# A change to a kernel

A Trainium2 kernel in raw Bass. Each change is traced through the code before it is run; then its result is given, and at the end why.

## The inputs

From the reference program:

~~~python
kernel_name = 'mk_adaln_ffn_d2_seqx_r8_b0f2a8'
~~~

The reference program's inputs, by name, type and shape:

~~~text
x: float32 [128, 32, 512]
itok_B_0_15: int32 [128]
itok_B_0_30: int32 [128]
L0_cond_weights: float32 [16, 32, 32]
L0_ffn_W_base: float32 [512, 512]
L0_ffn_b_base: float32 [512]
L0_ffn_enc0: float32 [32, 512]
L0_ffn_enc1: float32 [8, 512]
L0_ffn_coefs0: float32 [3, 512, 32]
L0_ffn_coefs1: float32 [3, 512, 8]
L0_ffn_mask0: bool [3, 512, 32]
L0_ffn_mask1: bool [3, 512, 8]
L1_cond_weights: float32 [32, 32, 32]
L1_ffn_kernel: bool [512, 512]
L1_ffn_scale: float32 []
~~~

## The kernel

This version passes the check below.

~~~python
from contextlib import ExitStack
import numpy as np
import concourse.bass as bass
from concourse import mybir
from concourse.bass import IndirectOffsetOnAxis
P = 128
SAMPLES, C, T = 128, 32, 512
PER_TILE = P // C
TILES = SAMPLES // PER_TILE
CHUNKS = T // P
KINDS0, KINDS1 = 16, 32
EXPERTS, R0, R1 = 3, 32, 8
R = R0 + R1
HALF = T // 2 + 1
SCALING = 16.0 / 32.0
LAYERS = 2
RING = 3
FIRST_MIX = 2
MIDDLE = TILES - 2
def fourier_basis():
    t = np.arange(HALF, dtype=np.float64)
    f = np.empty((T, HALF), np.float64)
    f[0] = 1.0 / np.sqrt(T)
    for k in range(1, (T - 1) // 2 + 1):
        angle = 2.0 * np.pi * ((k * t) % T) / T
        f[2 * k - 1] = np.sqrt(2.0 / T) * np.cos(angle)
        f[2 * k] = np.sqrt(2.0 / T) * np.sin(angle)
        f[2 * k, t * 2 % T == 0] = 0.0
    f[T - 1] = np.where(t % 2 == 0, 1.0, -1.0) / np.sqrt(T)
    return np.ascontiguousarray(f.reshape(P, CHUNKS // 2, 2, HALF).transpose(2, 0, 1, 3).astype(np.float32))
def build(nc, x, kind0, kind1, mix0, w_base, b_base, enc0, enc1, coefs0, coefs1, mask0, mask1,
          mix1, sign_bits, scale, basis, out):
    f32, f32r, u8 = mybir.dt.float32, mybir.dt.float32r, mybir.dt.uint8
    i32, u32 = mybir.dt.int32, mybir.dt.uint32
    ALU, ACT = mybir.AluOpType, mybir.ActivationFunctionType
    bf16 = mybir.dt.bfloat16
    x_tiles = x.rearrange("(n s) c t -> n (s c) t", s=PER_TILE)
    out_tiles = out.rearrange("(n s) c t -> n (s c) t", s=PER_TILE)
    mix_rows = [mix.rearrange("k c d -> (k c) d") for mix in (mix0, mix1)]
    ctx = ExitStack()
    with ctx:
        def sb(name, shape, dt):
            return ctx.enter_context(nc.sbuf_tensor(name, shape, dt))
        def bank(name):
            return ctx.enter_context(nc.psum_tensor(name, [P, T], f32))
        def sem(name):
            return ctx.enter_context(nc.semaphore(name))
        kinds = sb("kinds", [P, LAYERS, SAMPLES], i32)
        channel = sb("channel", [P, 1], i32)
        partition = sb("partition", [P, 1], i32)
        row_of = sb("row_of", [P, TILES, LAYERS], i32)
        row_now = sb("row_now", [P, RING, LAYERS], i32)
        gathered = sb("gathered", [P, RING, LAYERS, C], f32)
        blocks = sb("blocks", [P, RING, LAYERS, P], f32)
        idle = sb("idle", [P, T], bf16)
        w_sb = sb("w_sb", [P, CHUNKS, T], f32)
        basis_sb = sb("basis_sb", [P, 2, CHUNKS // 2, HALF], f32)
        coefs_sb = sb("coefs_sb", [P, EXPERTS, CHUNKS * R], f32)
        masks_sb = sb("masks_sb", [P, EXPERTS, CHUNKS * R], u8)
        masked = sb("masked", [P, EXPERTS, CHUNKS * R], f32)
        pair = sb("pair", [P, CHUNKS * R], f32)
        decode = sb("decode", [P, CHUNKS, P], f32)
        enc_sb = sb("enc_sb", [P, T], f32)
        odd_part = sb("odd_part", [P, HALF], f32)
        mirrored = sb("mirrored", [P, HALF], f32)
        constant2 = sb("constant2", [P, 1], f32)
        spectrum = sb("spectrum", [P, T], f32)
        bits_sb = sb("bits_sb", [P, CHUNKS, T], u8)
        a_high = sb("a_high", [P, CHUNKS, T], f32r)
        a_low = sb("a_low", [P, CHUNKS, T], f32r)
        b_sign = sb("b_sign", [P, CHUNKS, T], f32r)
        ident = sb("ident", [P, P], f32)
        bias = sb("bias", [P, T], f32)
        scale_sb = sb("scale_sb", [P, 1], f32)
        warm = sb("warm", [P, 1], f32)
        x_in = sb("x_in", [P, RING, T], f32)
        x1 = sb("x1", [P, RING, T], f32)
        y0_high = sb("y0_high", [P, T], f32r)
        y0_low = sb("y0_low", [P, T], f32r)
        y1_high = sb("y1_high", [P, T], f32r)
        y1_low = sb("y1_low", [P, T], f32r)
        y0_ps, y1_ps, f0_ps, f1_ps = bank("y0_ps"), bank("y1_ps"), bank("f0_ps"), bank("f1_ps")
        a_ps = [bank(f"a_ps{k}") for k in range(CHUNKS)]
        halves = [slice(half * T // 2, (half + 1) * T // 2) for half in range(2)]
        end_ps = [a_ps[half][:, 0:T // 2] for half in range(2)]
        odd_ps, even_ps = y1_ps[:, 0:HALF], f1_ps[:, 0:HALF]
        kinds_loaded, partition_ready, channel_ready, row_of_ready = sem("partition_ready"), sem("kinds_loaded"), sem("channel_ready"), sem("row_of_ready")
        blocks_zero, idle_zero = sem("blocks_zero"), sem("idle_zero")
        w_loaded = [sem(f"w_loaded{half}") for half in range(2)]
        basis_loaded = [sem(f"basis_loaded{parity}") for parity in range(2)]
        coefs_loaded, masks_loaded = sem("coefs_loaded"), sem("masks_loaded")
        enc_loaded, bits_loaded, bias_loaded, scale_loaded = (
            sem("enc_loaded"), sem("bits_loaded"), sem("bias_loaded"), sem("scale_loaded"))
        ident_zero, ident_ready = sem("ident_zero"), sem("ident_ready")
        masked_ready, pair_ready, decode_ready = sem("masked_ready"), sem("pair_ready"), sem("decode_ready")
        enc_zero, decode_zero = sem("enc_zero"), sem("decode_zero")
        odd_done, even_done, odd_ready = sem("odd_done"), sem("even_done"), sem("odd_ready")
        constant_ready, mirrored_ready, spectrum_ready = sem("constant_ready"), sem("mirrored_ready"), sem("spectrum_ready")
        a_done, a_high_ready, a_low_ready, b_ready = sem("a_done"), sem("a_high_ready"), sem("a_low_ready"), sem("b_ready")
        x_loaded = [sem(f"x_loaded{s}") for s in range(RING)]
        stored = [sem(f"stored{s}") for s in range(RING)]
        rows_gathered = [sem(f"rows_gathered{s}") for s in range(RING)]
        rows_named = sem("rows_named")
        expanded = sem("expanded")
        ended = sem("ended")
        biased = sem("biased")
        mixed0, y0_high_ready, y0_low_ready, fed0, x1_ready = (
            sem("mixed0"), sem("y0_high_ready"), sem("y0_low_ready"), sem("fed0"), sem("x1_ready"))
        mixed1, y1_high_ready, y1_low_ready, fed1, out_ready = (
            sem("mixed1"), sem("y1_high_ready"), sem("y1_low_ready"), sem("fed1"), sem("out_ready"))
        block = ctx.enter_context(nc.Block())
        def load_w(queue, half):
            part = slice(half * T // 2, (half + 1) * T // 2)
            queue.dma_start(w_sb[:, :, part], w_base.rearrange("(c p) d -> p c d", p=P)[:, :, part]).then_inc(w_loaded[half], 16)
        @block.sync
        def _(sp):
            sp.dma_start(kinds[:, 0, :], kind0.partition_broadcast(P)).then_inc(kinds_loaded, 16)
            load_w(sp, 0)
            sp.dma_start(coefs_sb[:, :, CHUNKS * R0:], coefs1.rearrange("e (p q) r -> p e (q r)", q=CHUNKS)).then_inc(coefs_loaded, 16)
            sp.dma_start(basis_sb[:, 1], basis[1]).then_inc(basis_loaded[1], 16)
            sp.wait_ge(enc_zero, 1)
            sp.dma_start(enc_sb[0:R0, :], enc0).then_inc(enc_loaded, 16)
            sp.dma_start(enc_sb[R0:R, :], enc1).then_inc(enc_loaded, 16)
            sp.dma_start(bias[:, :], b_base.partition_broadcast(P)).then_inc(bias_loaded, 16)
            sp.dma_start(x_in[:, 1, :], x_tiles[1]).then_inc(x_loaded[1], 16)
            sp.dma_start(bits_sb[:, :, :], sign_bits.rearrange("(c p) f -> p c f", p=P)).then_inc(bits_loaded, 16)
            sp.dma_start(scale_sb[:, :], scale.partition_broadcast(P)).then_inc(scale_loaded, 16)
            sp.dma_start(x_in[:, 2, :], x_tiles[2]).then_inc(x_loaded[2], 16)
            def load(tile, slot):
                sp.wait_ge(mixed0, tile - RING + 1)
                sp.wait_ge(biased, tile - RING + 1)
                sp.dma_start(x_in[:, slot, :], x_tiles[bass.ds(tile, 1)].rearrange("a p t -> (a p) t")
                             ).then_inc(x_loaded[slot], 16)
            def store(tile, slot):
                sp.wait_ge(out_ready, tile + 1)
                sp.dma_start(out_tiles[bass.ds(tile, 1)].rearrange("a p t -> (a p) t"), x1[:, slot, :]
                             ).then_inc(stored[slot], 16)
            looped = (TILES - RING) // RING * RING
            with sp.Fori(0, looped, RING) as base:
                for u in range(RING):
                    load(base + u + RING, u)
                    store(base + u, u)
            for tile in range(looped, TILES - 1):
                if tile + RING < TILES:
                    load(tile + RING, tile % RING)
                store(tile, tile % RING)
            for half, columns in enumerate(halves):
                sp.wait_ge(out_ready, TILES + half)
                sp.dma_start(out_tiles[TILES - 1][:, columns], x1[:, (TILES - 1) % RING, columns]).then_inc(ended, 16)
            for slot in range(RING):
                sp.wait_ge(stored[slot], 16 * len(range(slot, TILES - 1, RING)))
            sp.wait_ge(ended, 32)
        @block.gpsimd
        def _(pool):
            pool.dma_start(masks_sb[:, :, 0:CHUNKS * R0], mask0.rearrange("e (p q) r -> p e (q r)", q=CHUNKS)).then_inc(masks_loaded, 16)
            pool.dma_start(masks_sb[:, :, CHUNKS * R0:], mask1.rearrange("e (p q) r -> p e (q r)", q=CHUNKS)).then_inc(masks_loaded, 16)
            nc.gpsimd.iota(partition[:, :], pattern=[[0, 1]], base=0, channel_multiplier=1).then_inc(partition_ready, 1)
            nc.gpsimd.memset(ident[:, :], 0.0).then_inc(ident_zero, 1)
            pool.wait_ge(ident_zero, 1)
            nc.gpsimd.affine_select(out=ident[:, :], in_=ident[:, :], compare_op=ALU.not_equal, fill=1.0, base=0,
                                    pattern=[[-1, P]], channel_multiplier=1).then_inc(ident_ready, 1)
            nc.gpsimd.memset(enc_sb[:, :], 0.0).then_inc(enc_zero, 1)
            def gather(rows, slot):
                for layer in range(LAYERS):
                    nc.gpsimd.indirect_dma_start(gathered[:, slot, layer, :], None, mix_rows[layer],
                                                 IndirectOffsetOnAxis(rows[:, layer:layer + 1].bitcast(u32), 0)
                                                 ).then_inc(rows_gathered[slot], 16)
            def add_bias(slot, turn):
                pool.wait_ge(x_loaded[slot], 16 * turn + 16)
                nc.gpsimd.tensor_tensor(out=x1[:, slot, :], in0=x_in[:, slot, :], in1=bias[:, :],
                                        op=ALU.add).then_inc(biased, 1)
            def name_rows(tile, slot):
                nc.gpsimd.tensor_copy(row_now[:, slot, :], row_of[:, bass.ds(tile, 1), :].rearrange("p a l -> p (a l)")
                                      ).then_inc(rows_named, 1)
            def prepare(tile, slot, turn, recycled=True, more=True):
                if more:
                    pool.wait_ge(expanded, PER_TILE * (tile + 1))
                    name_rows(tile + RING, slot)
                    pool.wait_ge(rows_named, tile + 1)
                if recycled:
                    pool.wait_ge(stored[slot], 16 * turn)
                add_bias(slot, turn)
                if more:
                    gather(row_now[:, slot, :], slot)
            pool.wait_ge(row_of_ready, PER_TILE)
            gather(row_of[:, 0, :], 0)
            for slot in range(1, RING):
                gather(row_of[:, slot, :], slot)
            pool.wait_ge(bias_loaded, 16)
            for slot in range(RING):
                prepare(slot, slot, 0, recycled=False)
            with pool.Fori(1, TILES // RING - 1) as turn:
                for slot in range(RING):
                    prepare(turn * RING + slot, slot, turn)
            for tile in range((TILES // RING - 1) * RING, TILES):
                prepare(tile, tile % RING, tile // RING, more=(tile + RING < TILES))
        @block.scalar
        def _(act):
            act.dma_start(kinds[:, 1, :], kind1.partition_broadcast(P)).then_inc(kinds_loaded, 16)
            act.dma_start(coefs_sb[:, :, 0:CHUNKS * R0], coefs0.rearrange("e (p q) r -> p e (q r)", q=CHUNKS)).then_inc(coefs_loaded, 16)
            act.dma_start(basis_sb[:, 0], basis[0]).then_inc(basis_loaded[0], 16)
            act.dma_start(x_in[:, 0, :], x_tiles[0]).then_inc(x_loaded[0], 16)
            load_w(act, 1)
            act.wait_ge(idle_zero, 1)
            nc.scalar.activation(warm[:, :], idle[:, 0:1], ACT.Copy)
            def expand(slot, turn):
                act.wait_ge(rows_gathered[slot], 16 * LAYERS * (turn + 1))
                for j in range(PER_TILE):
                    part = slice(j * C, (j + 1) * C)
                    nc.scalar.activation(blocks[part, slot, :, part], gathered[part, slot, :, :], ACT.Copy).then_inc(expanded, 1)
            act.wait_ge(odd_done, 1)
            nc.scalar.activation(odd_part[:, :], odd_ps, ACT.Copy, scale=SCALING).then_inc(odd_ready, 1)
            act.wait_ge(blocks_zero, 1)
            expand(0, 0)
            def high0(count):
                act.wait_ge(mixed0, count)
                nc.scalar.activation(y0_high[:, :], y0_ps[:, :], ACT.Copy).then_inc(y0_high_ready, 1)
            def high1(count):
                act.wait_ge(mixed1, count)
                nc.scalar.activation(y1_high[:, :], y1_ps[:, :], ACT.Copy).then_inc(y1_high_ready, 1)
            for k in range(CHUNKS):
                if k == FIRST_MIX:
                    high0(1)
                act.wait_ge(a_done, k + 1)
                nc.scalar.activation(a_high[:, k, :], a_ps[k][:, :], ACT.Copy).then_inc(a_high_ready, 1)
            expand(1, 0)
            expand(2, 0)
            high0(2)
            with act.Fori(0, MIDDLE // RING - 1) as turn:
                for u in range(RING):
                    high1(turn * RING + u + 1)
                    expand(u, turn + 1)
                    high0(turn * RING + u + 3)
            for tile in range(MIDDLE - RING, MIDDLE):
                high1(tile + 1)
                if tile + RING < TILES:
                    expand(tile % RING, tile // RING + 1)
                high0(tile + 3)
            high1(TILES - 1)
            high1(TILES)
        @block.vector
        def _(dve):
            nc.vector.memset(idle[:, :], 0.0).then_inc(idle_zero, 1)
            nc.vector.memset(blocks[:, :, :, :], 0.0).then_inc(blocks_zero, 1)
            nc.vector.memset(decode[:, :, :], 0.0).then_inc(decode_zero, 1)
            dve.wait_ge(partition_ready, 1)
            nc.vector.tensor_scalar(channel[:, :], partition[:, :], C - 1, None, ALU.bitwise_and).then_inc(channel_ready, 1)
            dve.wait_ge(channel_ready, 1)
            dve.wait_ge(kinds_loaded, 16 * LAYERS)
            for j in range(PER_TILE):
                part = slice(j * C, (j + 1) * C)
                nc.vector.tensor_scalar(row_of[part, :, :].rearrange("p n l -> p l n"), kinds[part, :, j::PER_TILE], float(C), channel[part, :],
                                        ALU.mult, ALU.add).then_inc(row_of_ready, 1)
            dve.wait_ge(coefs_loaded, 32)
            dve.wait_ge(masks_loaded, 32)
            nc.vector.tensor_tensor(out=masked[:, :, :], in0=coefs_sb[:, :, :], in1=masks_sb[:, :, :], op=ALU.mult).then_inc(masked_ready, 1)
            dve.wait_ge(masked_ready, 1)
            nc.vector.tensor_tensor(out=pair[:, :], in0=masked[:, 0, :], in1=masked[:, 1, :], op=ALU.add).then_inc(pair_ready, 1)
            dve.wait_ge(pair_ready, 1)
            dve.wait_ge(decode_zero, 1)
            for first, rank, at in ((0, R0, 0), (CHUNKS * R0, R1, R0)):
                part = slice(first, first + CHUNKS * rank)
                nc.vector.tensor_tensor(out=decode[:, :, at:at + rank], in0=pair[:, part].rearrange("p (q r) -> p q r", r=rank),
                                        in1=masked[:, 2, part].rearrange("p (q r) -> p q r", r=rank), op=ALU.add).then_inc(decode_ready, 1)
            dve.wait_ge(odd_ready, 1)
            nc.vector.tensor_scalar(constant2[:, :], odd_part[:, 0:1], 2.0, None, ALU.mult).then_inc(constant_ready, 1)
            dve.wait_ge(constant_ready, 1)
            nc.vector.tensor_scalar(mirrored[:, :], odd_part[:, :], -1.0, constant2[:, :], ALU.mult, ALU.add).then_inc(mirrored_ready, 1)
            dve.wait_ge(mirrored_ready, 1)
            dve.wait_ge(even_done, 1)
            nc.vector.scalar_tensor_tensor(out=spectrum[:, 0:HALF], in0=even_ps, scalar=SCALING, in1=odd_part[:, :],
                                           op0=ALU.mult, op1=ALU.add).then_inc(spectrum_ready, 1)
            nc.vector.scalar_tensor_tensor(out=spectrum[:, T - 1:HALF - 1:-1], in0=even_ps[:, 1:HALF - 1], scalar=SCALING,
                                           in1=mirrored[:, 1:HALF - 1], op0=ALU.mult, op1=ALU.add).then_inc(spectrum_ready, 1)
            def low0(count):
                dve.wait_ge(y0_high_ready, count)
                nc.vector.tensor_tensor(out=y0_low[:, :], in0=y0_ps[:, :], in1=y0_high[:, :].bitcast(f32),
                                        op=ALU.subtract).then_inc(y0_low_ready, 1)
            def low1(count):
                dve.wait_ge(y1_high_ready, count)
                nc.vector.tensor_tensor(out=y1_low[:, :], in0=y1_ps[:, :], in1=y1_high[:, :].bitcast(f32),
                                        op=ALU.subtract).then_inc(y1_low_ready, 1)
            def residual0(slot, count):
                dve.wait_ge(biased, count)
                dve.wait_ge(fed0, count)
                nc.vector.tensor_tensor(out=x1[:, slot, :], in0=f0_ps[:, :], in1=x1[:, slot, :],
                                        op=ALU.add).then_inc(x1_ready, 1)
            def residual1(slot, count):
                dve.wait_ge(fed1, count)
                nc.vector.scalar_tensor_tensor(out=x1[:, slot, :], in0=f1_ps[:, :], scalar=scale_sb[:, 0:1],
                                               in1=x1[:, slot, :], op0=ALU.mult, op1=ALU.add).then_inc(out_ready, 1)
            for k in range(CHUNKS):
                if k == FIRST_MIX:
                    low0(1)
                dve.wait_ge(a_high_ready, k + 1)
                nc.vector.tensor_tensor(out=a_low[:, k, :], in0=a_ps[k][:, :], in1=a_high[:, k, :].bitcast(f32),
                                        op=ALU.subtract).then_inc(a_low_ready, 1)
            residual0(0, 1)
            dve.wait_ge(bits_loaded, 16)
            nc.vector.tensor_scalar(b_sign[:, :, :], bits_sb[:, :, :], 2.0, -1.0, ALU.mult, ALU.add).then_inc(b_ready, 1)
            low0(2)
            dve.wait_ge(scale_loaded, 16)
            with dve.Fori(1, 1 + MIDDLE, RING) as base:
                for u in range(RING):
                    low1(base + u)
                    residual0((1 + u) % RING, base + u + 1)
                    low0(base + u + 2)
                    residual1(u, base + u)
            low1(TILES - 1)
            residual0((TILES - 1) % RING, TILES)
            dve.wait_ge(fed1, TILES - 1)
            low1(TILES)
            residual1((TILES - 2) % RING, TILES - 1)
            for half, columns in enumerate(halves):
                dve.wait_ge(fed1, TILES + half)
                nc.vector.scalar_tensor_tensor(out=x1[:, (TILES - 1) % RING, columns], in0=end_ps[half], scalar=scale_sb[:, 0:1],
                                               in1=x1[:, (TILES - 1) % RING, columns], op0=ALU.mult, op1=ALU.add).then_inc(out_ready, 1)
        @block.tensor
        def _(pe):
            pe.wait_ge(idle_zero, 1)
            def warm_up(count):
                for _ in range(count):
                    nc.tensor.matmul(f0_ps[:, :], idle[:, 0:P], idle[:, :], start=True, stop=True)
            def turn_w(half):
                pe.wait_ge(w_loaded[half], 16)
                for k in (2 * half, 2 * half + 1):
                    for c in range(CHUNKS):
                        nc.tensor.matmul(a_ps[k][:, c * P:(c + 1) * P], w_sb[:, c, k * P:(k + 1) * P], ident[:, :],
                                         start=(c == 0), stop=False, is_transpose=True, skip_group_check=True)
            warm_up(10)
            pe.wait_ge(ident_ready, 1)
            turn_w(0)
            warm_up(2)
            pe.wait_ge(decode_ready, 2)
            for parity, to, done in ((0, odd_ps, odd_done), (1, even_ps, even_done)):
                pe.wait_ge(basis_loaded[parity], 16)
                for n in range(CHUNKS // 2):
                    last = nc.tensor.matmul(to, decode[:, 2 * n + parity, :], basis_sb[:, parity, n, :],
                                            start=(n == 0), stop=(n == CHUNKS // 2 - 1))
                last.then_inc(done, 1)
            def mix(to, of, slot, layer):
                for k in range(CHUNKS):
                    last = nc.tensor.matmul(to[:, k * P:(k + 1) * P], of[:, k * P:(k + 1) * P],
                                            blocks[:, slot, layer, :], start=True, stop=True)
                return last
            def mix0_tile(tile, slot, turn):
                pe.wait_ge(x_loaded[slot], 16 * turn + 16)
                pe.wait_ge(expanded, PER_TILE * (tile + 1))
                mix(y0_ps, x_in[:, slot, :], slot, 0).then_inc(mixed0, 1)
            def mix1_tile(tile, slot):
                pe.wait_ge(x1_ready, tile + 1)
                mix(y1_ps, x1[:, slot, :], slot, 1).then_inc(mixed1, 1)
            def feed0(count, first=False):
                pe.wait_ge(y0_high_ready, count)
                def high(k):
                    if first:
                        pe.wait_ge(a_low_ready, k + 1)
                    for a in (a_high, a_low):
                        last = nc.tensor.matmul(f0_ps[:, :], y0_high[:, k * P:(k + 1) * P], a[:, k, :],
                                                start=(k == 0 and a is a_high), stop=(k == CHUNKS - 1 and a is a_low))
                    return last
                for k in range(CHUNKS - 1):
                    high(k)
                pe.wait_ge(y0_low_ready, count)
                if first:
                    pe.wait_ge(a_high_ready, CHUNKS)
                for k in range(CHUNKS):
                    nc.tensor.matmul(f0_ps[:, :], y0_low[:, k * P:(k + 1) * P], a_high[:, k, :], start=False, stop=False)
                high(CHUNKS - 1).then_inc(fed0, 1)
            def feed1_high(count, to=f1_ps[:, :], columns=slice(0, T)):
                pe.wait_ge(y1_high_ready, count)
                for k in range(CHUNKS):
                    nc.tensor.matmul(to, y1_high[:, k * P:(k + 1) * P], b_sign[:, k, columns], start=(k == 0), stop=False)
            def feed1_low(count, to=f1_ps[:, :], columns=slice(0, T)):
                pe.wait_ge(y1_low_ready, count)
                for k in range(CHUNKS):
                    last = nc.tensor.matmul(to, y1_low[:, k * P:(k + 1) * P], b_sign[:, k, columns],
                                            start=False, stop=(k == CHUNKS - 1))
                last.then_inc(fed1, 1)
            turn_w(1)
            pe.wait_ge(enc_loaded, 32)
            pe.wait_ge(spectrum_ready, 2)
            for k in range(CHUNKS):
                if k == FIRST_MIX:
                    mix0_tile(0, 0, 0)
                nc.tensor.matmul(a_ps[k][:, :], enc_sb[:, k * P:(k + 1) * P], spectrum[:, :],
                                 start=False, stop=True, skip_group_check=True).then_inc(a_done, 1)
            feed0(1, first=True)
            mix0_tile(1, 1, 0)
            def step(tile, u, turn, first=False):
                mix1_tile(tile - 1, u % RING)
                feed0(tile + 1)
                mix0_tile(tile + 1, (u + 2) % RING, turn)
                if first:
                    pe.wait_ge(b_ready, 1)
                else:
                    pe.wait_ge(out_ready, tile - 1)
                feed1_high(tile)
                feed1_low(tile)
            for u in range(RING):
                step(1 + u, u, (2 + u) // RING, first=(u == 0))
            with pe.Fori(1, MIDDLE // RING) as turn:
                for u in range(RING):
                    step(turn * RING + 1 + u, u, turn + (2 + u) // RING)
            mix1_tile(TILES - 2, (TILES - 2) % RING)
            feed0(TILES)
            pe.wait_ge(out_ready, TILES - 2)
            feed1_high(TILES - 1)
            mix1_tile(TILES - 1, (TILES - 1) % RING)
            feed1_low(TILES - 1)
            for half in range(2):
                feed1_high(TILES, end_ps[half], halves[half])
            for half in range(2):
                feed1_low(TILES, end_ps[half], halves[half])
INPUTS = ["x", "itok_B_0_15", "itok_B_0_30", "L0_cond_weights", "L0_ffn_W_base", "L0_ffn_b_base", "L0_ffn_enc0",
          "L0_ffn_enc1", "L0_ffn_coefs0", "L0_ffn_coefs1", "L0_ffn_mask0", "L0_ffn_mask1", "L1_cond_weights",
          "L1_ffn_kernel", "L1_ffn_scale"]
def kernel(**inputs):
    import concourse.bacc as bacc
    from concourse.bass_utils import run_bass_kernel_spmd
    nc = bacc.Bacc("TRN2", target_bir_lowering=False, num_devices=1)
    arrays = {name: np.ascontiguousarray(inputs[name]) for name in INPUTS}
    arrays["fourier_basis"] = fourier_basis()
    args = [nc.dram_tensor(f"in_{name}", a.shape, mybir.dt.from_np(a.dtype), kind="ExternalInput").ap()
            for name, a in arrays.items()]
    out = nc.dram_tensor("out_x", (SAMPLES, C, T), mybir.dt.float32, kind="ExternalOutput").ap()
    build(nc, *args, out)
    result = run_bass_kernel_spmd(nc, [{f"in_{name}": a for name, a in arrays.items()}], core_ids=[0])
    return result.results[0]["out_x"]
~~~

## The check

Each version is built for the chip and then run in the instruction-level simulator with its race detector on. The run must end, and the outputs must be finite and agree with the reference within bounds. A version can fail by a data race, a semaphore race, a deadlock, NaN or inf, wrong values, a read of memory that it has not written, or a refusal by the build. The simulator fills memory that was never written with NaN and refuses most reads of bytes that still belong to an earlier tile.

## Change 1, to the kernel above

~~~diff
--- before.py
+++ after.py
@@ -15,7 +15,7 @@
 SCALING = 16.0 / 32.0
 LAYERS = 2
 RING = 3
-FIRST_MIX = 2
+FIRST_MIX = 3
 MIDDLE = TILES - 2
 def fourier_basis():
     t = np.arange(HALF, dtype=np.float64)
@@ -61,10 +61,13 @@
         pair = sb("pair", [P, CHUNKS * R], f32)
         decode = sb("decode", [P, CHUNKS, P], f32)
         enc_sb = sb("enc_sb", [P, T], f32)
+        enc_halves = sb("enc_halves", [P, T], f32r)
         odd_part = sb("odd_part", [P, HALF], f32)
         mirrored = sb("mirrored", [P, HALF], f32)
         constant2 = sb("constant2", [P, 1], f32)
         spectrum = sb("spectrum", [P, T], f32)
+        spectrum_high = sb("spectrum_high", [P, T], f32r)
+        spectrum_low = sb("spectrum_low", [P, T], f32r)
         bits_sb = sb("bits_sb", [P, CHUNKS, T], u8)
         a_high = sb("a_high", [P, CHUNKS, T], f32r)
         a_low = sb("a_low", [P, CHUNKS, T], f32r)
@@ -83,8 +86,10 @@
         a_ps = [bank(f"a_ps{k}") for k in range(CHUNKS)]
         halves = [slice(half * T // 2, (half + 1) * T // 2) for half in range(2)]
         end_ps = [a_ps[half][:, 0:T // 2] for half in range(2)]
+        mirror_halves = [slice(0, HALF), slice(HALF, T)]
         odd_ps, even_ps = y1_ps[:, 0:HALF], f1_ps[:, 0:HALF]
-        kinds_loaded, partition_ready, channel_ready, row_of_ready = sem("partition_ready"), sem("kinds_loaded"), sem("channel_ready"), sem("row_of_ready")
+        kinds_loaded, partition_ready, channel_ready, row_of_ready = (
+            sem("kinds_loaded"), sem("partition_ready"), sem("channel_ready"), sem("row_of_ready"))
         blocks_zero, idle_zero = sem("blocks_zero"), sem("idle_zero")
         w_loaded = [sem(f"w_loaded{half}") for half in range(2)]
         basis_loaded = [sem(f"basis_loaded{parity}") for parity in range(2)]
@@ -96,6 +101,8 @@
         enc_zero, decode_zero = sem("enc_zero"), sem("decode_zero")
         odd_done, even_done, odd_ready = sem("odd_done"), sem("even_done"), sem("odd_ready")
         constant_ready, mirrored_ready, spectrum_ready = sem("constant_ready"), sem("mirrored_ready"), sem("spectrum_ready")
+        enc_high_ready, enc_halves_ready = sem("enc_high_ready"), sem("enc_halves_ready")
+        spectrum_high_ready, spectrum_low_ready = sem("spectrum_high_ready"), sem("spectrum_low_ready")
         a_done, a_high_ready, a_low_ready, b_ready = sem("a_done"), sem("a_high_ready"), sem("a_low_ready"), sem("b_ready")
         x_loaded = [sem(f"x_loaded{s}") for s in range(RING)]
         stored = [sem(f"stored{s}") for s in range(RING)]
@@ -112,6 +119,9 @@
         def load_w(queue, half):
             part = slice(half * T // 2, (half + 1) * T // 2)
             queue.dma_start(w_sb[:, :, part], w_base.rearrange("(c p) d -> p c d", p=P)[:, :, part]).then_inc(w_loaded[half], 16)
+        def load_enc(queue, row):
+            queue.dma_start(enc_sb[row:row + R0, :], enc0).then_inc(enc_loaded, 16)
+            queue.dma_start(enc_sb[row + R0:row + R, :], enc1).then_inc(enc_loaded, 16)
         @block.sync
         def _(sp):
             sp.dma_start(kinds[:, 0, :], kind0.partition_broadcast(P)).then_inc(kinds_loaded, 16)
@@ -119,8 +129,7 @@
             sp.dma_start(coefs_sb[:, :, CHUNKS * R0:], coefs1.rearrange("e (p q) r -> p e (q r)", q=CHUNKS)).then_inc(coefs_loaded, 16)
             sp.dma_start(basis_sb[:, 1], basis[1]).then_inc(basis_loaded[1], 16)
             sp.wait_ge(enc_zero, 1)
-            sp.dma_start(enc_sb[0:R0, :], enc0).then_inc(enc_loaded, 16)
-            sp.dma_start(enc_sb[R0:R, :], enc1).then_inc(enc_loaded, 16)
+            load_enc(sp, 0)
             sp.dma_start(bias[:, :], b_base.partition_broadcast(P)).then_inc(bias_loaded, 16)
             sp.dma_start(x_in[:, 1, :], x_tiles[1]).then_inc(x_loaded[1], 16)
             sp.dma_start(bits_sb[:, :, :], sign_bits.rearrange("(c p) f -> p c f", p=P)).then_inc(bits_loaded, 16)
@@ -200,16 +209,23 @@
             act.dma_start(coefs_sb[:, :, 0:CHUNKS * R0], coefs0.rearrange("e (p q) r -> p e (q r)", q=CHUNKS)).then_inc(coefs_loaded, 16)
             act.dma_start(basis_sb[:, 0], basis[0]).then_inc(basis_loaded[0], 16)
             act.dma_start(x_in[:, 0, :], x_tiles[0]).then_inc(x_loaded[0], 16)
-            load_w(act, 1)
             act.wait_ge(idle_zero, 1)
             nc.scalar.activation(warm[:, :], idle[:, 0:1], ACT.Copy)
+            act.wait_ge(enc_zero, 1)
+            load_enc(act, P // 2)
+            load_w(act, 1)
             def expand(slot, turn):
                 act.wait_ge(rows_gathered[slot], 16 * LAYERS * (turn + 1))
                 for j in range(PER_TILE):
                     part = slice(j * C, (j + 1) * C)
                     nc.scalar.activation(blocks[part, slot, :, part], gathered[part, slot, :, :], ACT.Copy).then_inc(expanded, 1)
+            act.wait_ge(enc_loaded, 64)
+            nc.scalar.activation(enc_halves[:, :], enc_sb[:, :], ACT.Copy).then_inc(enc_high_ready, 1)
             act.wait_ge(odd_done, 1)
             nc.scalar.activation(odd_part[:, :], odd_ps, ACT.Copy, scale=SCALING).then_inc(odd_ready, 1)
+            for n, columns in enumerate(mirror_halves):
+                act.wait_ge(spectrum_ready, n + 1)
+                nc.scalar.activation(spectrum_high[:, columns], spectrum[:, columns], ACT.Copy).then_inc(spectrum_high_ready, 1)
             act.wait_ge(blocks_zero, 1)
             expand(0, 0)
             def high0(count):
@@ -260,8 +276,14 @@
             dve.wait_ge(decode_zero, 1)
             for first, rank, at in ((0, R0, 0), (CHUNKS * R0, R1, R0)):
                 part = slice(first, first + CHUNKS * rank)
-                nc.vector.tensor_tensor(out=decode[:, :, at:at + rank], in0=pair[:, part].rearrange("p (q r) -> p q r", r=rank),
-                                        in1=masked[:, 2, part].rearrange("p (q r) -> p q r", r=rank), op=ALU.add).then_inc(decode_ready, 1)
+                for row in (0, P // 2):
+                    nc.vector.tensor_tensor(out=decode[:, :, row + at:row + at + rank],
+                                            in0=pair[:, part].rearrange("p (q r) -> p q r", r=rank),
+                                            in1=masked[:, 2, part].rearrange("p (q r) -> p q r", r=rank),
+                                            op=ALU.add).then_inc(decode_ready, 1)
+            dve.wait_ge(enc_high_ready, 1)
+            nc.vector.tensor_tensor(out=enc_halves[P // 2:P, :], in0=enc_sb[P // 2:P, :], in1=enc_halves[P // 2:P, :].bitcast(f32),
+                                    op=ALU.subtract).then_inc(enc_halves_ready, 1)
             dve.wait_ge(odd_ready, 1)
             nc.vector.tensor_scalar(constant2[:, :], odd_part[:, 0:1], 2.0, None, ALU.mult).then_inc(constant_ready, 1)
             dve.wait_ge(constant_ready, 1)
@@ -289,6 +311,10 @@
                 dve.wait_ge(fed1, count)
                 nc.vector.scalar_tensor_tensor(out=x1[:, slot, :], in0=f1_ps[:, :], scalar=scale_sb[:, 0:1],
                                                in1=x1[:, slot, :], op0=ALU.mult, op1=ALU.add).then_inc(out_ready, 1)
+            for n, columns in enumerate(mirror_halves):
+                dve.wait_ge(spectrum_high_ready, n + 1)
+                nc.vector.tensor_tensor(out=spectrum_low[:, columns], in0=spectrum[:, columns], in1=spectrum_high[:, columns].bitcast(f32),
+                                        op=ALU.subtract).then_inc(spectrum_low_ready, 1)
             for k in range(CHUNKS):
                 if k == FIRST_MIX:
                     low0(1)
@@ -331,7 +357,7 @@
             pe.wait_ge(ident_ready, 1)
             turn_w(0)
             warm_up(2)
-            pe.wait_ge(decode_ready, 2)
+            pe.wait_ge(decode_ready, 4)
             for parity, to, done in ((0, odd_ps, odd_done), (1, even_ps, even_done)):
                 pe.wait_ge(basis_loaded[parity], 16)
                 for n in range(CHUNKS // 2):
@@ -378,13 +404,16 @@
                                             start=False, stop=(k == CHUNKS - 1))
                 last.then_inc(fed1, 1)
             turn_w(1)
-            pe.wait_ge(enc_loaded, 32)
-            pe.wait_ge(spectrum_ready, 2)
+            pe.wait_ge(enc_halves_ready, 1)
+            pe.wait_ge(spectrum_high_ready, 2)
             for k in range(CHUNKS):
-                if k == FIRST_MIX:
-                    mix0_tile(0, 0, 0)
-                nc.tensor.matmul(a_ps[k][:, :], enc_sb[:, k * P:(k + 1) * P], spectrum[:, :],
+                nc.tensor.matmul(a_ps[k][:, :], enc_halves[:, k * P:(k + 1) * P], spectrum_high[:, :],
+                                 start=False, stop=False, skip_group_check=True)
+            pe.wait_ge(spectrum_low_ready, 2)
+            for k in range(CHUNKS):
+                nc.tensor.matmul(a_ps[k][:, :], enc_halves[:, k * P:(k + 1) * P], spectrum_low[:, :],
                                  start=False, stop=True, skip_group_check=True).then_inc(a_done, 1)
+            mix0_tile(0, 0, 0)
             feed0(1, first=True)
             mix0_tile(1, 1, 0)
             def step(tile, u, turn, first=False):
~~~

### Trace

1. The diff in order:
 - `FIRST_MIX` goes from 2 to 3.
 - New SBUF tensors are `enc_halves`, `spectrum_high` and `spectrum_low`, all f32r `[P, T]`.
 - `mirror_halves` is `[0:257]` and `[257:512]`.
 - Four semaphores have their names straightened, and four new ones are added.
 - `load_enc` fills `enc_sb` rows 0..39 from sync and rows 64..103 from scalar. `load_w(act, 1)` moves later.
 - ScalarE gains a copy of `enc_sb` and two copies of `spectrum`.
 - VectorE writes `decode` at columns 0.. and 64.., rewrites `enc_halves[64:128]`, and writes `spectrum_low`.
 - TensorE waits for `decode_ready` 4, runs two passes into `a_ps[0..3]`, then runs `mix0_tile(0, 0, 0)`.

2. Names. The old line bound the variable `kinds_loaded` to `sem("partition_ready")`; the new one binds it to its own name. The four variables still have four distinct semaphores, so no wait changes meaning. The four new names are each made once.

3. Space. The three additions are 3 × 2048 = 6144 bytes per partition. The large existing tensors are `a_high`, `a_low`, `b_sign` at 24576, `w_sb` 8192, the y tensors 8192, and `x_in` with `x1` 12288. The total is near 90 KiB, far from 208 KiB. All 8 PSUM banks were already in use and none is added.

4. Encoder load. Can either queue's DMA overtake the memset? `sp.wait_ge(enc_zero, 1)` and `act.wait_ge(enc_zero, 1)` both precede their loads. For row = 64 the ranges are 64:96 and 96:104, with shapes `[32, 512]` and `[8, 512]` as before, disjoint from 0:40. Four DMAs add 64, and the only remaining wait is `act.wait_ge(enc_loaded, 64)`, the full sum, so partial counts from several DMAs cannot satisfy it early. Rows 40..63 and 104..127 hold zeros from the memset. Every byte read by the copy is written.

5. `enc_halves`. ScalarE writes all 128 rows, rounded to f32r, then increments `enc_high_ready`. VectorE waits for it and writes rows 64..127 as `enc_sb - enc_halves`. The output and `in1` are the same elements at the same positions, and both are 4 bytes wide. `tensor_tensor` has no two-port mode, so the half-split hazard of overlapping operands does not arise. Both inputs start at partition 64, the same quadrant, so the Trainium skill's hang condition for two SBUF inputs is not met. TensorE waits for `enc_halves_ready`, which follows the ScalarE copy through VectorE's wait. Rows 0..63 are therefore ordered too.

6. `decode`. The loop runs ranks 32 and 8 with row 0 and 64: columns 0:32, 64:96, 32:40, 96:104. The shapes are `[128, 4, rank]` on all sides. There are four increments, and the new TensorE wait is 4. Columns 40..63 and 104..127 remain zero after `decode_zero`. The product thus puts the same 40 spectrum rows at partitions 0..39 and 64..103, with zeros elsewhere. The PSUM outputs still use all 128 partitions, so `odd_part`, `mirrored` and `spectrum` are fully written.

7. Algebra. Is anything counted twice? Rows 0..39 of `enc_halves` hold high(E), rows 64..103 hold low(E) = E − high(E). Contracting over both against `spectrum_high` gives E·high(S). The second pass gives E·low(S). Their sum is E·S, apart from the rounding of the low parts. Each block k adds two matmuls with `start=False` onto the transposed W. The fp32 transposes in `turn_w` set the bits over all columns, with `start` only at c = 0, and nothing clears them afterwards. The accumulation holds. `turn_w(0)` and `turn_w(1)` both precede these passes on TensorE.

8. Halves of `spectrum`. HALF = 257. The first VectorE write covers 0..256; the second, `T - 1:HALF - 1:-1`, covers 511..257, that is 255 elements, matching `even_ps[:, 1:256]`. ScalarE waits for 1, then 2, and both increments come from VectorE in order, so count 1 means the first half. It writes `spectrum_high` 0..256 and 257..511. VectorE's `spectrum_low` waits for `spectrum_high_ready` 1 and 2, which also orders its reread of `spectrum` behind its own writes through ScalarE. TensorE waits for 2 on each before its reads.

9. Operand legality. Both matmul operands are f32r, 128 by 128 and 128 by 512, one bank out. The producers are ScalarE copies and VectorE subtractions with f32r outputs, the same form that makes `a_high` and `a_low`. No f32 operand is mixed into an f32r matmul.

10. Could the startup deadlock? Pool zeros `enc_sb` before `row_of_ready`, so the loads proceed. `idle_zero` is VectorE's first instruction. Scalar issues its loads, including `load_w(act, 1)`, then waits for `enc_loaded` 64, which needs only DMAs. VectorE needs kinds, coefs and masks, then `enc_high_ready`. TensorE reaches `odd_done` after `decode_ready` 4, `w_loaded[0]` and the basis. ScalarE makes `odd_part`; VectorE makes the mirror and spectrum; ScalarE copies each half. TensorE's `turn_w(1)` has its load issued. VectorE's low halves release the second pass. No cycle appears.

11. The changed first mix. TensorE posts `a_done` 1..4, then `mix0_tile` waits for x slot 0 at 16 and `expanded` 4. ScalarE's `expand(0, 0)` comes before its k loop and depends on gathers, whose indices need `row_of_ready` 4, given early by VectorE. ScalarE copies k = 0, 1, 2, then `high0(1)` waits for `mixed0` 1, then k = 3. VectorE does k = 0, 1, 2, `low0(1)`, k = 3. TensorE's `feed0(1, first=True)` uses `a_low_ready` 1, 2, 3, then `y0_low_ready` 1 and `a_high_ready` 4, and finally `a_low_ready` 4. ScalarE's k = 3 needs only `a_done` 4, already posted. This closes without a circle; with TensorE posting all four before the mix, nothing requires k = 3 earlier.

12. Banks. During the second pass TensorE writes `a_ps[k+1]` while ScalarE and then VectorE read `a_ps[k]`, whose `a_done` is on its last matmul. The first pass is wholly earlier. VectorE's `a_low` read waits for `a_high_ready`. `y0_ps` is written by the mix, read by ScalarE, then VectorE; `mix0_tile(1, 1, 0)` follows `y0_low_ready` 1 inside `feed0`. The old reads of `y1_ps` and `f1_ps` end before `spectrum_ready` 2, which precedes `spectrum_high_ready` 2, so the later mix and feed writes stay ordered.

13. Steady state. For the middle tile 15 and the last tiles, `mixed0`, `expanded`, `fed0` and `out_ready` get the same number of increments as before: still one `mixed0` for tile 0 and one for tile 1 before `step`. `end_ps` reuses `a_ps[0]` and `a_ps[1]` only after `feed0` waited for `a_low_ready` 4. The loops need no new values.

14. Weighing. No fault was found. The riskiest new access is the in-place `enc_halves[P // 2:P, :]` rewrite before TensorE's read, closed by `dve.wait_ge(enc_high_ready, 1)` and `pe.wait_ge(enc_halves_ready, 1)`. What remains is numeric margin of the f32r split, which the low passes cover. The forecast is that the version passes.

Verdict before the run: it passes the check (chance of passing: 90 in 100).

### Result

The version passed the check.

## Why change 1 passed

A near version failed with a data race:

~~~text
RaceCondition: Serialization hazard (Pool instruction with Q7 core 4 reading SBUF partitions 64-79 then Pool instruction with Q7 core 0 reading SBUF partitions 64-79): the earlier instruction completes at semaphore $143 >= 32 and engine Pool has only waited for $143 >= 0 when the current instruction issues; two Q7 cores both reading, or both writing, the same 16 SBUF partitions at the same time can corrupt data and hang the Pool engine (seen on trn2 hardware). Make the Pool engine wait for the earlier instruction's completion before it issues the current one.
Earlier instruction:
[cut]
~~~

From that version to this one:

~~~diff
--- before.py
+++ after.py
@@ -194,9 +194,5 @@
             pool.wait_ge(row_of_ready, PER_TILE)
             gather(row_of[:, 0, :], 0)
-            gather(row_of[:, 1, :], 1)
-            pool.wait_ge(enc_high_ready, 1)
-            nc.gpsimd.tensor_tensor(out=enc_halves[P // 2:P, :], in0=enc_sb[P // 2:P, :], in1=enc_halves[P // 2:P, :].bitcast(f32),
-                                    op=ALU.subtract).then_inc(enc_halves_ready, 1)
-            for slot in range(2, RING):
+            for slot in range(1, RING):
                 gather(row_of[:, slot, :], slot)
             pool.wait_ge(bias_loaded, 16)
@@ -214,9 +210,9 @@
             act.dma_start(basis_sb[:, 0], basis[0]).then_inc(basis_loaded[0], 16)
             act.dma_start(x_in[:, 0, :], x_tiles[0]).then_inc(x_loaded[0], 16)
+            act.wait_ge(idle_zero, 1)
+            nc.scalar.activation(warm[:, :], idle[:, 0:1], ACT.Copy)
             act.wait_ge(enc_zero, 1)
             load_enc(act, P // 2)
             load_w(act, 1)
-            act.wait_ge(idle_zero, 1)
-            nc.scalar.activation(warm[:, :], idle[:, 0:1], ACT.Copy)
             def expand(slot, turn):
                 act.wait_ge(rows_gathered[slot], 16 * LAYERS * (turn + 1))
@@ -286,4 +282,7 @@
                                             in1=masked[:, 2, part].rearrange("p (q r) -> p q r", r=rank),
                                             op=ALU.add).then_inc(decode_ready, 1)
+            dve.wait_ge(enc_high_ready, 1)
+            nc.vector.tensor_tensor(out=enc_halves[P // 2:P, :], in0=enc_sb[P // 2:P, :], in1=enc_halves[P // 2:P, :].bitcast(f32),
+                                    op=ALU.subtract).then_inc(enc_halves_ready, 1)
             dve.wait_ge(odd_ready, 1)
             nc.vector.tensor_scalar(constant2[:, :], odd_part[:, 0:1], 2.0, None, ALU.mult).then_inc(constant_ready, 1)
~~~

The easiest place to break was the half-height subtraction `out=enc_halves[P // 2:P, :]`, whose operands start at partition 64.

In the near version it ran as `nc.gpsimd.tensor_tensor` between gathers. By the message, Q7 cores are counted from the operand's start partition, so core 0 read partitions 64-79 there. Core 4 read the same partitions for an earlier full-height Pool instruction. `pool.wait_ge(enc_high_ready, 1)` waited only for ScalarE, and Pool had waited for `$143 >= 0` where 32 was needed. The earlier instruction is likely the second-layer gather of slot 0 or 1, because each `rows_gathered[slot]` reaches 32 after two increments of 16. Its text is cut.

The passing version issues the same subtraction as `nc.vector.tensor_tensor`, which uses no Q7 cores. The Pool compute operands and gather tiles and indices that remain start at partition 0, so each core keeps its own 16 partitions. The data are ordered by `dve.wait_ge(enc_high_ready, 1)` before the rewrite and `pe.wait_ge(enc_halves_ready, 1)` before TensorE reads. The core-overlap rule comes from the message, which says the hazard was seen on trn2 hardware. The near version was not run on a chip here.

The trace in hindsight. The forecast was right. Step 5 decided it by following the `enc_halves` rewrite from `enc_high_ready` to `enc_halves_ready` and checking both SBUF inputs at partition 64. One detail is false: step 1 says that four semaphores have their names straightened, but only `kinds_loaded` and `partition_ready` had theirs swapped, while `channel_ready` and `row_of_ready` already carried their own. Nothing in the verdict rests on it. Recounts agree: four `enc_sb` loads give 64, `decode_ready` reaches 4, and the second mirror half has 255 elements. Step 3's "near 90 KiB" adds up to about 85 KiB. The trace did not consider what the subtraction's start partition would mean on Pool, so the real reason for its engine stayed unstated. The pass settles, for the simulator, step 14's doubt about the numeric margin of the f32r split and step 10's doubt about startup.

To carry over. When a partial-height compute instruction is placed on Pool or moved off it, compare its operands' start partition with those of neighbouring Pool instructions, and look for a Pool wait on the earlier one's completion wherever different Q7 cores would touch the same 16 partitions.
